# A change to a kernel

A Trainium2 kernel in raw Bass. Each change is traced through the code before it is run; then its result is given, and at the end why.

## The inputs

The reference program's inputs, by name, type and shape:

~~~text
L0_attn_x: float32 [8, 512, 128]
L0_attn_Wq: float32 [128, 128]
L0_attn_bq: float32 [128]
L0_attn_Wk: float32 [128, 128]
L0_attn_bk: float32 [128]
L0_attn_Wv: float32 [128, 128]
L0_attn_bv: float32 [128]
L0_attn_gamma: float32 [128]
L0_attn_beta: float32 [128]
L0_ffn_ln_scale: float32 [128]
L0_ffn_ln_bias: float32 [128]
L0_ffn_attn_w: float32 [128, 128]
L0_ffn_attn_b: float32 [128]
L0_ffn_gate_w: float32 [8, 128]
L0_ffn_w1: float32 [8, 128, 512]
L0_ffn_b1: float32 [8, 512]
L0_ffn_w2: float32 [8, 512, 128]
L0_ffn_b2: float32 [8, 128]
L0_ffn_next_w: float32 [128, 128]
L0_ffn_next_b: float32 [128]
~~~

## The kernel

This version passes the check below. Parts that the changes do not touch are left out, as marked.

~~~python
from contextlib import ExitStack
import concourse.bass as bass
from concourse import mybir
F32 = mybir.dt.float32
BF16 = mybir.dt.bfloat16
I32 = mybir.dt.int32
ALU = mybir.AluOpType
ACT = mybir.ActivationFunctionType
AX = mybir.AxisListType
P = 128
B, T, C = 8, 512, 128
HEADS, DH = 16, 8
E, HID = 8, 512
MB = 2
NT = B * T // P
TB = T // P
STEPS = B // MB
MT = NT // MB
GROUPS = ((0, 2 * TB), (2 * TB, NT - 2 * TB))
EC = T // 2
HC = HID // P
G = 4
NG = HEADS // G
PARTS = 3
VW = DH + 1
SPLIT = PARTS * PARTS * DH
MROW = SPLIT
BIG = 2.0 ** 100
SCALE = float(DH) ** -0.5
RSQRT_SEED = 0x5F3759DF
TOP12 = -4096
class Tokens:
    def __init__(self, eng):
        self.eng, self.counts = eng, {}
    def next(self, sem, n=1):
        key = id(sem)
        count = self.counts.get(key, (sem, 0))[1] + n
        self.counts[key] = (sem, count)
        return count
    def settle(self):
        for sem, count in self.counts.values():
            self.eng.sem_inc(sem, -count)
        self.counts = {}
def rsqrt_newton(link, dve, y, t, a, steps):
    link(dve.tensor_scalar(t.bitcast(I32), a.bitcast(I32), 1, None, ALU.logical_shift_right))
    link(dve.tensor_scalar(y.bitcast(I32), t.bitcast(I32), -1, RSQRT_SEED, ALU.mult, ALU.add))
    for _ in range(steps):
        link(dve.tensor_tensor(t, y, y, ALU.mult))
        link(dve.tensor_tensor(t, t, a, ALU.mult))
        link(dve.tensor_scalar(t, t, -0.5, 1.5, ALU.mult, ALU.add))
        link(dve.tensor_tensor(y, y, t, ALU.mult))
def row_sum(link, add, total, s16, s8, s4, s2, src):
    link(add(s16, src[:, :, 0:16], src[:, :, 16:32], ALU.add))
    for k in range(2, 8):
        link(add(s16, s16, src[:, :, 16 * k:16 * k + 16], ALU.add))
    v = s16.rearrange("p n (a b l) -> p n a b l", a=2, b=2)
    link(add(s8, v[:, :, :, 0, :], v[:, :, :, 1, :], ALU.add))
    link(add(s4, s8[:, :, 0, :], s8[:, :, 1, :], ALU.add))
    v = s4.rearrange("p n (a b) -> p n a b", b=2)
    link(add(s2, v[:, :, :, 0], v[:, :, :, 1], ALU.add))
    link(add(total, s2[:, :, 0], s2[:, :, 1], ALU.add))
def build(nc, x, wq, wk, wv, wattn, wnext, w1, w2, cols, rows, out):
    with ExitStack() as ctx:
        build_program(nc, ctx, x, wq, wk, wv, wattn, wnext, w1, w2, cols, rows, out)
def build_program(nc, ctx, x, wq, wk, wv, wattn, wnext, w1, w2, cols, rows, out):
    def sb(name, shape, dt=F32, where=ctx):
        return where.enter_context(nc.sbuf_tensor(name, shape, dt))
    def sem(name):
        return ctx.enter_context(nc.semaphore(name))
    x_tiles = x.rearrange("b (n p) c -> p (b n) c", p=P)
    out_tiles = out.rearrange("b (n p) c -> p (b n) c", p=P)
    parts_dram = nc.dram_tensor("parts_scratch", (B, 2, PARTS, DH, HEADS, T), BF16, kind="Internal").ap()
    mask_dram = nc.dram_tensor("mask_scratch", (NT, P), BF16, kind="Internal").ap()
    x_all = sb("x_all", [P, NT, C])
    xn_all = sb("xn_all", [P, NT, C])
    gate_all = sb("gate_all", [P, NT, C])
    v_all = sb("v_all", [P, NT, HEADS * VW])
    zero_all = sb("zero_all", [P, NT])
    live_all = sb("live_all", [P, NT])
    ones_b = sb("ones_b", [PARTS, T], BF16)
    ident = sb("ident", [P, P])
    ident_b = sb("ident_b", [P, P], BF16)
    causal = sb("causal", [P, P], BF16)
    causalT = sb("causalT", [P, P], BF16)
    rows_sb = sb("rows_sb", [P, 4, C])
    banks = ctx.enter_context(nc.psum_tensor("banks", [P, 8, 512], F32))
    with ExitStack() as one:
        def s1(name, shape, dt=F32):
            return sb(name, shape, dt, one)
        wq_sb, wk_sb, wv_sb = s1("wq_sb", [P, C]), s1("wk_sb", [P, C]), s1("wv_sb", [P, C])
        wattn_sb, wnext_sb = s1("wattn_sb", [P, C]), s1("wnext_sb", [P, C])
        w1_sb = s1("w1_sb", [P, E, HID])
        w2_sb = s1("w2_sb", [P, E, HC, C])
        cols_sb = s1("cols_sb", [P, cols.shape[1]])
        bq, bk, ln_scale, ln_bias, attn_b = (cols_sb[:, k:k + 1] for k in range(5))
        b2 = [cols_sb[:, 5 + e:6 + e] for e in range(E)]
        b1 = [[cols_sb[:, 5 + E + HC * e + j:6 + E + HC * e + j] for j in range(HC)] for e in range(E)]
# ... lines 98 to 100 left out
        bias_rows = s1("bias_rows", [P, 2, C], BF16)
        s16, s8, s4 = s1("s16", [P, NT, 16]), s1("s8", [P, NT, 2, 4]), s1("s4", [P, NT, 4])
        s2 = s1("s2", [P, NT, 2])
        win = s1("win", [P, NT, 4])
        small = s1("small", [P, 16, NT])
        cen = s1("cen", [P, NT, C])
        work = s1("work", [P, NT, C])
        quo = s1("quo", [P, TB, C])
        qhi = s1("qhi", [P, TB, C])
        qlo = s1("qlo", [P, TB, C])
        xn_st = s1("xn_st", [P, STEPS, TB, C])
        xl_st = s1("xl_st", [P, STEPS, TB, C])
        norm2 = s1("norm2", [P, STEPS, 2, TB])
        xnT = s1("xnT", [P, 2, T])
        xlT = s1("xlT", [P, T])
        xaP = s1("xaP", [P, T])
        xaT = s1("xaT", [P, T])
        hid = s1("hid", [P, 2, HC, EC])
# ... lines 119 to 121 left out
        parts = s1("parts", [P, 2, PARTS, T], BF16)
        gel = s1("gel", [P, T])
        tah = s1("tah", [P, T])
        mask_b = s1("mask_b", [P, NT], BF16)
        maskT = s1("maskT", [NT, P], BF16)
        TRX, TRL, QB, KB, VB, XB, H0B = range(7)
        x_in = [sem(f"x_in{k}") for k in range(len(GROUPS))]
        rows_in, bias_ready = sem("rows_in"), sem("bias_ready")
        var_ready, pool_self = sem("var_ready"), sem("pool_self")
        w_in, w_ffn_in = sem("w_in"), sem("w_ffn_in")
        blank, consts = sem("blank"), sem("consts")
        dve_self, act_self = sem("dve_self"), sem("act_self")
        xn_ready, sums_ready = sem("xn_ready"), sem("sums_ready")
        xl_ready, xn_kept = sem("xl_ready"), [sem(f"xn_kept{n}") for n in range(STEPS)]
        keep_ready = sem("keep_ready")
        norm_free = sem("norm_free")
        trx_done, trl_done = sem("trx_done"), sem("trl_done")
        q_done, k_done, v_done = sem("q_done"), sem("k_done"), sem("v_done")
        xa_done, h_done, eo_done, next_done = sem("xa_done"), sem("h_done"), sem("eo_done"), sem("next_done")
        xnT_ready, xlT_ready = sem("xnT_ready"), sem("xlT_ready")
        split_ready, mid_ready = sem("split_ready"), sem("mid_ready")
        xaP_ready, hid_ready, eoT_ready = sem("xaP_ready"), sem("hid_ready"), sem("eoT_ready")
        tah_ready, vb_free = sem("tah_ready"), sem("vb_free")
        rest_ready, low_ready = sem("rest_ready"), sem("low_ready")
        xaT_ready, gate_done = sem("xaT_ready"), sem("gate_done")
        parts_out = [sem("q_parts_out"), sem("k_parts_out")]
        mask_ready, maskT_done, maskT_ready, mask_out = (sem(n) for n in (
# ... lines 149 to 166 left out
        with nc.Block() as block:
            @block.sync
            def _(sp):
                for k, (t0, n) in enumerate(GROUPS):
                    sp.dma_start(x_all[:, t0:t0 + n, :], x_tiles[:, t0:t0 + n, :]).then_inc(x_in[k], 16)
                    if k == 0:
                        sp.dma_start(rows_sb[:, :, :],
                                     rows.unsqueeze(0).broadcast_to([P, 4, C])).then_inc(rows_in, 16)
                    if k == 1:
                        for dst, src in ((wq_sb, wq), (wk_sb, wk), (wattn_sb, wattn), (wv_sb, wv), (wnext_sb, wnext)):
                            sp.dma_start(dst[:, :], src).then_inc(w_in, 16)
                        sp.dma_start(cols_sb[:, :], cols).then_inc(w_in, 16)
# ... lines 179 to 181 left out
                with sp.Fori(0, MB) as m:
                    tok = Tokens(sp)
                    for n in range(STEPS):
                        sp.wait_ge(keep_ready, tok.next(keep_ready))
                        sp.dma_start(xn_all[:, bass.ds(m * MT + TB * n, TB), :], xn_st[:, n]).then_inc(xn_kept[n], 16)
                        for o in range(2):
                            sp.wait_ge(low_ready, tok.next(low_ready))
                            for k in range(PARTS):
                                dst = parts_dram[bass.ds(m * STEPS + n, 1), o, k].rearrange("b d h t -> (b h) d t")
                                sp.dma_start(dst, parts[:, o, k, :]).then_inc(parts_out[o], 16)
                    tok.settle()
                sp.wait_ge(maskT_ready, 1)
                sp.dma_start(mask_dram, maskT[:, :]).then_inc(mask_out, 16)
                sp.wait_ge(mask_out, 16)
            @block.gpsimd
            def _(pool):
                pool.memset(ident[:, :], 0.0).then_inc(blank, 1)
                pool.memset(ident_b[:, :], 0.0).then_inc(blank, 1)
                pool.memset(causal[:, :], 0.0).then_inc(blank, 1)
# ... lines 201 to 204 left out
                pool.wait_ge(blank, 7)
                for t in (ident, ident_b):
                    pool.affine_select(out=t[:, :], in_=t[:, :], compare_op=ALU.not_equal, fill=1.0, base=0,
                                       pattern=[[-1, P]], channel_multiplier=1).then_inc(blank, 1)
# ... lines 209 to 213 left out
                pool.wait_ge(blank, 12)
                pool.sem_inc(consts, 2)
                pool.sem_inc(gate_done, 1)
                chain = [0]
                def link(ins):
                    chain[0] += 1
                    ins.then_inc(pool_self, 1)
                    pool.wait_ge(pool_self, chain[0])
# ... lines 222 to 227 left out
                for p in range(PARTS):
                    on_p = slice(32 * p, 32 * p + 1)
                    link(pool.tensor_copy(bias_rows[on_p, :, :], bias_part[on_p, p]))
                pool.sem_inc(bias_ready, 1)
                pool.wait_ge(x_in[1], 16)
                variances(link, pool, GROUPS[1])
                pool.sem_inc(var_ready, 1)
                def rows3(t):
                    return t[:, :].rearrange("p (n c) -> p n c", c=C)
                def attended_rows(tok, n):
                    pool.wait_ge(xaP_ready, tok.next(xaP_ready))
                    pool.tensor_tensor(xaT[:, :], xaP[:, :], xnT[:, n % 2, :], ALU.add).then_inc(xaT_ready, 1)
                def gate(tok, m, n):
                    pool.wait_ge(tah_ready, tok.next(tah_ready))
                    pool.tensor_tensor(tah[:, :], tah[:, :], gel[:, :], ALU.mult).then_inc(blank, 1)
                    pool.wait_ge(blank, 1)
                    pool.sem_inc(blank, -1)
                    pool.tensor_tensor(gate_all[:, bass.ds(m * (STEPS * TB) + n * TB, TB), :],
                                       rows3(tah), rows3(gel), ALU.add).then_inc(gate_done, 1)
                pool.sem_inc(blank, -12)
                with pool.Fori(0, MB) as m:
                    tok = Tokens(pool)
                    for n in range(STEPS):
                        if n > 0:
                            attended_rows(tok, n)
                        for o in range(2):
                            pool.wait_ge(split_ready, tok.next(split_ready))
                            pool.tensor_tensor(rest[:, o, :], full[:, o, :], parts[:, o, 0, :],
                                               ALU.subtract).then_inc(rest_ready, 1)
                        if n == 0:
                            attended_rows(tok, n)
                        else:
                            gate(tok, m, n - 1)
                        for o in range(2):
                            pool.wait_ge(mid_ready, tok.next(mid_ready))
                            pool.tensor_tensor(parts[:, o, 2, :], rest[:, o, :], parts[:, o, 1, :],
                                               ALU.subtract).then_inc(low_ready, 1)
                    gate(tok, m, STEPS - 1)
                    tok.settle()
            @block.vector
            def _(dve):
                chain = [0]
                def link(ins):
                    chain[0] += 1
                    ins.then_inc(dve_self, 1)
                    dve.wait_ge(dve_self, chain[0])
                tt = dve.tensor_tensor
                def roots(group):
                    at = slice(group[0], group[0] + group[1])
                    a_, y_, t_, s_, sh_, sl_, r_, nr_, rem_ = (v[:, at] for v in (a, y, t, s, sh, sl, r, nr, rem))
                    rsqrt_newton(link, dve, y_, t_, a_, 3)
                    link(tt(s_, a_, y_, ALU.mult))
                    link(dve.tensor_scalar(sh_.bitcast(I32), s_.bitcast(I32), TOP12, None, ALU.bitwise_and))
                    link(tt(sl_, s_, sh_, ALU.subtract))
                    link(tt(t_, sh_, sh_, ALU.mult))
                    link(tt(rem_, a_, t_, ALU.subtract))
                    link(tt(t_, sh_, sl_, ALU.mult))
                    link(dve.scalar_tensor_tensor(out=rem_, in0=t_, scalar=-2.0, in1=rem_, op0=ALU.mult, op1=ALU.add))
                    link(tt(t_, sl_, sl_, ALU.mult))
                    link(tt(rem_, rem_, t_, ALU.subtract))
                    link(tt(t_, rem_, y_, ALU.mult))
                    link(dve.scalar_tensor_tensor(out=s_, in0=t_, scalar=0.5, in1=s_, op0=ALU.mult, op1=ALU.add))
                    link(dve.tensor_scalar(sh_.bitcast(I32), s_.bitcast(I32), TOP12, None, ALU.bitwise_and))
                    link(tt(sl_, s_, sh_, ALU.subtract))
                    link(dve.reciprocal(r_, s_))
                    link(dve.tensor_scalar(nr_, r_, -1.0, None, ALU.mult))
                def quotients(m, n):
                    tiles = slice(m * MT + TB * n, m * MT + TB * n + TB)
                    cu, wu = cen[:, tiles, :], work[:, tiles, :]
                    link(tt(quo[:, :, :], cu, r[:, tiles].unsqueeze(2).broadcast_to([P, TB, C]), ALU.mult))
                    link(dve.tensor_scalar(qhi[:, :, :].bitcast(I32), quo[:, :, :].bitcast(I32), TOP12, None, ALU.bitwise_and))
                    link(tt(qlo[:, :, :], quo[:, :, :], qhi[:, :, :], ALU.subtract))
                    if m > 0:
                        dve.wait_ge(norm_free, n + 1)
                        dve.wait_ge(xn_kept[n], 16)
                    for in0, by, in1, op, dst in (
                            (qhi, sh, cu, ALU.subtract, wu), (qlo, sh, wu, ALU.add, wu),
                            (qhi, sl, wu, ALU.add, wu), (qlo, sl, wu, ALU.add, wu),
                            (wu, nr, quo, ALU.add, xn_st[:, n])):
                        for k in range(TB):
                            at = m * MT + TB * n + k
                            ins = dve.scalar_tensor_tensor(out=dst[:, k, :], in0=in0[:, k, :], scalar=by[:, at:at + 1],
                                                           in1=in1[:, k, :], op0=ALU.mult, op1=op)
                        link(ins)
                    dve.sem_inc(xn_ready, 1)
                    dve.sem_inc(keep_ready, 1)
                def second_roots(group):
                    at = slice(group[0], group[0] + group[1])
                    link(dve.tensor_scalar(v2[:, at], var[:, at], 1.0 / C, None, ALU.mult))
                    link(tt(v2[:, at], v2[:, at], r[:, at], ALU.mult))
                    link(tt(v2[:, at], v2[:, at], r[:, at], ALU.mult))
                    link(dve.tensor_scalar(v2[:, at], v2[:, at], 1e-5, None, ALU.add))
                    rsqrt_newton(link, dve, y2[:, at], t[:, at], v2[:, at], 3)
                def sums(m, n):
                    tiles = slice(m * MT + TB * n, m * MT + TB * n + TB)
                    row_sum(link, tt, rem[:, tiles], s16[:, tiles, :], s8[:, tiles, :, :], s4[:, tiles, :],
                            s2[:, tiles, :], xn_st[:, n])
                    link(dve.scalar_tensor_tensor(out=norm2[:, n, 1], in0=rem[:, tiles], scalar=-1.0 / C,
                                                  in1=y2[:, tiles], op0=ALU.mult, op1=ALU.mult))
                    link(dve.tensor_copy(norm2[:, n, 0], y2[:, tiles]))
                    dve.sem_inc(sums_ready, 1)
                    link(dve.tensor_scalar(zero_all[:, tiles], rem[:, tiles], 0.0, None, ALU.is_equal))
                dve.wait_ge(x_in[0], 16)
                variances(link, dve, GROUPS[0])
                roots(GROUPS[0])
                quotients(0, 0)
                second_roots(GROUPS[0])
                sums(0, 0)
                quotients(0, 1)
                sums(0, 1)
                dve.wait_ge(var_ready, 1)
                roots(GROUPS[1])
                quotients(0, 2)
                second_roots(GROUPS[1])
                sums(0, 2)
                quotients(0, 3)
                sums(0, 3)
                for n in range(STEPS):
                    quotients(1, n)
                    sums(1, n)
                link(dve.tensor_scalar(live_all[:, :], zero_all[:, :], -1.0, 1.0, ALU.mult, ALU.add))
                dve.tensor_scalar(mask_b[:, :], zero_all[:, :], -BIG, None, ALU.mult).then_inc(mask_ready, 1)
            @block.scalar
            def _(act):
                act.wait_ge(w_in, 16 * 6)
                act.wait_ge(consts, 1)
                act.sem_inc(vb_free, 1)
                act.sem_inc(parts_out[0], 16 * PARTS)
                act.sem_inc(parts_out[1], 16 * PARTS)
                with act.Fori(0, MB) as m:
                    tok = Tokens(act)
                    def second_norm(n):
                        act.wait_ge(sums_ready, tok.next(sums_ready))
                        for k in range(TB):
                            ins = act.activation(xl_st[:, n, k, :], xn_st[:, n, k, :], ACT.Identity,
                                                 bias=norm2[:, n, 1, k:k + 1], scale=norm2[:, n, 0, k:k + 1])
                        ins.then_inc(xl_ready, 1)
                    def norm_out(n):
                        act.wait_ge(trx_done, tok.next(trx_done))
                        act.activation(xnT[:, n % 2, :], banks[:, TRX, :], ACT.Copy).then_inc(xnT_ready, 1)
                    def second_out():
                        act.wait_ge(trl_done, tok.next(trl_done))
                        act.activation(xlT[:, :], banks[:, TRL, :], ACT.Identity, bias=ln_bias,
                                       scale=ln_scale).then_inc(xlT_ready, 1)
                    def product_out():
                        act.wait_ge(xa_done, tok.next(xa_done))
                        act.activation(xaP[:, :], banks[:, XB, :], ACT.Identity, bias=attn_b).then_inc(xaP_ready, 1)
                    def gelu_out(n):
                        act.wait_ge(next_done, tok.next(next_done))
                        act.wait_ge(gate_done, tok.next(gate_done))
                        act.activation(gel[:, :], banks[:, VB, :], ACT.Gelu).then_inc(act_self, 1)
                        act.wait_ge(act_self, tok.next(act_self))
                        act.sem_inc(vb_free, 1)
                        if n + 1 < STEPS:
                            product_out()
                        act.activation(tah[:, :], gel[:, :], ACT.Tanh, scale=0.5).then_inc(tah_ready, 1)
                    norm_out(0)
                    for n in range(STEPS):
                        for o, bias, done in ((0, bq, q_done), (1, bk, k_done)):
                            act.wait_ge(done, tok.next(done))
                            act.wait_ge(parts_out[o], tok.next(parts_out[o], 16 * PARTS))
                            act.activation(full[:, o, :], banks[:, QB + o, :], ACT.Relu, bias=bias)
                            act.activation(parts[:, o, 0, :], banks[:, QB + o, :], ACT.Relu,
                                           bias=bias).then_inc(split_ready, 1)
                        act.wait_ge(v_done, tok.next(v_done))
                        at = bass.ds(m * (STEPS * TB) + n * TB, TB)
                        act.activation(v_all[:, at, :].rearrange("p n (h w) -> p n h w", w=VW)[:, :, :, 0:DH],
                                       banks[:, VB, :].rearrange("p (n h d) -> p n h d", n=TB, d=DH),
                                       ACT.Relu).then_inc(vb_free, 1)
                        if n == 0:
                            second_norm(0)
                            second_out()
                            product_out()
                        for h in range(2):
                            bank = H0B if h == 0 else QB
                            for j in range(HC):
                                if j % 2 == 0:
                                    act.wait_ge(h_done, tok.next(h_done))
                                ins = act.activation(hid[:, h, j, :],
                                                     banks[:, bank + j // 2, EC * (j % 2):EC * (j % 2) + EC],
                                                     ACT.Gelu, bias=b1[2 * n + h][j])
                            ins.then_inc(hid_ready, 1)
                            act.wait_ge(rest_ready, tok.next(rest_ready))
                            act.activation(parts[:, h, 1, :], rest[:, h, :], ACT.Copy).then_inc(mid_ready, 1)
                        if n + 1 < STEPS:
                            second_norm(n + 1)
                        act.wait_ge(eo_done, tok.next(eo_done))
                        for h in range(2):
                            ins = act.activation(eoT[:, EC * h:EC * h + EC], banks[:, XB, EC * h:EC * h + EC],
                                                 ACT.Identity, bias=b2[2 * n + h])
                        ins.then_inc(eoT_ready, 1)
                        if n + 1 < STEPS:
                            second_out()
                            norm_out(n + 1)
                        gelu_out(n)
                    tok.settle()
                act.wait_ge(maskT_done, 1)
                act.activation(maskT[:, :], banks[:, TRX, :].bitcast(BF16)[0:NT, 0:P],
                               ACT.Copy).then_inc(maskT_ready, 1)
            @block.tensor
            def _(pe):
                mm = pe.matmul
                pe.wait_ge(w_in, 16 * 6)
                pe.wait_ge(consts, 2)
                with pe.Fori(0, MB) as m:
                    tok = Tokens(pe)
                    def transposes(n, ready, rows_u, bank, done):
                        pe.wait_ge(ready, tok.next(ready))
                        for k in range(TB):
                            ins = pe.transpose(banks[:, bank, P * k:P * k + P], rows_u[:, n, k, :], ident[:, :])
                        ins.then_inc(done, 1)
                    def normed(n):
                        transposes(n, xn_ready, xn_st, TRX, trx_done)
                    def second_normed(n):
                        transposes(n, xl_ready, xl_st, TRL, trl_done)
                    def attn_product():
                        pe.wait_ge(xlT_ready, tok.next(xlT_ready))
                        mm(banks[:, XB, :], wattn_sb[:, :], xlT[:, :], start=True, stop=True).then_inc(xa_done, 1)
                    def bias_first(row):
                        mm(banks[:, VB, :], ones_p[:, :], bias_rows[:, row:row + 1, :].broadcast_to([P, TB, C]),
                           start=True, stop=False)
                    def next_product():
                        pe.wait_ge(eoT_ready, tok.next(eoT_ready))
                        bias_first(1)
                        for k in range(TB):
                            ins = mm(banks[:, VB, P * k:P * k + P], eoT[:, P * k:P * k + P], wnext_sb[:, :],
                                     start=False, stop=(k == TB - 1))
                        ins.then_inc(next_done, 1)
                    normed(0)
                    for n in range(STEPS):
                        xT = xnT[:, n % 2, :]
                        pe.wait_ge(xnT_ready, tok.next(xnT_ready))
                        mm(banks[:, QB, :], wq_sb[:, :], xT, start=True, stop=True).then_inc(q_done, 1)
                        mm(banks[:, KB, :], wk_sb[:, :], xT, start=True, stop=True).then_inc(k_done, 1)
                        pe.wait_ge(vb_free, tok.next(vb_free))
                        if n == 0:
                            pe.wait_ge(bias_ready, 1)
                        bias_first(0)
                        for k in range(TB):
                            ins = mm(banks[:, VB, P * k:P * k + P], xT[:, P * k:P * k + P], wv_sb[:, :],
                                     start=False, stop=(k == TB - 1))
                        ins.then_inc(v_done, 1)
                        if n == 0:
                            second_normed(0)
                            attn_product()
                        pe.wait_ge(xaT_ready, tok.next(xaT_ready))
                        if n == 0:
                            pe.wait_ge(w_ffn_in, 32)
                        for h in range(2):
                            bank = H0B if h == 0 else QB
                            if h == 1:
                                pe.wait_ge(vb_free, tok.next(vb_free))
                            for j in range(HC):
                                ins = mm(banks[:, bank + j // 2, EC * (j % 2):EC * (j % 2) + EC],
                                         w1_sb[:, 2 * n + h, P * j:P * j + P], xaT[:, EC * h:EC * h + EC],
                                         start=True, stop=True)
                                if h == 0 and j == 0:
                                    ins.then_inc(norm_free, 1)
                                if j % 2 == 1:
                                    ins.then_inc(h_done, 1)
                        for h in range(2):
                            pe.wait_ge(hid_ready, tok.next(hid_ready))
                            for j in range(HC):
                                ins = mm(banks[:, XB, EC * h:EC * h + EC], w2_sb[:, 2 * n + h, j, :],
                                         hid[:, h, j, :], start=(j == 0), stop=(j == HC - 1))
                        ins.then_inc(eo_done, 1)
                        if n + 1 < STEPS:
                            second_normed(n + 1)
                            normed(n + 1)
                        next_product()
                        if n + 1 < STEPS:
                            attn_product()
                    tok.settle()
                pe.wait_ge(mask_ready, 1)
                pe.transpose(banks[:, TRX, :].bitcast(BF16)[0:NT, 0:P], mask_b[:, :],
                             ident_b[:, :]).then_inc(maskT_done, 1)
    with ExitStack() as two:
        def s2b(name, shape, dt=F32):
            return sb(name, shape, dt, two)
        STACK = MROW + 1 + PARTS
        UNIT_DMAS = 16 * (PARTS + 3)
        SCHUNKS = ([(3, (h,)) for h in range(G)] + [(2, (h,)) for h in range(G)]
                   + [(1, (0, 1)), (1, (2, 3)), (0, (0, 1)), (0, (2, 3))])
        KCHUNKS = [(TB - 1 - q, heads) for q, heads in SCHUNKS]
        NCH, RING = len(SCHUNKS), 3
        assert NCH % RING == 0
        PT0 = [sum(G * (T - P * i) for i in range(k)) for k in range(TB + 1)]
        qx = s2b("qx", [P, NG, G, T], BF16)
        kx = s2b("kx", [P, NG, G, T], BF16)
        vg = s2b("vg", [P, NG, TB, G * VW])
        pt = s2b("pt", [P, PT0[TB]])
        mx = s2b("mx", [P, 2, G, TB])
        mneg = s2b("mneg", [P, 2, G * TB])
# ... lines 521 to 543 left out
        ot_done, ots_ready, otr_done = sem("ot_done"), sem("ots_ready"), sem("otr_done")
        dve_self, act_self, pool_self = sem("dve_self2"), sem("act_self2"), sem("pool_self2")
        mx_ready, stats_ready, res_free, out_ready, out_stored, out_free = (sem(n) for n in (
            "mx_ready", "stats_ready", "res_free", "out_ready", "out_stored", "out_free"))
        with nc.Block() as block:
            @block.sync
            def _(sp):
# ... lines 551 to 565 left out
                def maxima(tok, g):
                    sp.wait_ge(mT_ready, tok.next(mT_ready))
                    sp.dma_start(qx[MROW + 1:STACK, g].rearrange("p h (n t) -> p (h n) t", t=P),
                                 mT[:, g % 2, :]).then_inc(mrow_in[g % 2], 16)
                def batch(b, first, last):
                    tok = Tokens(sp)
                    for g in range(NG):
                        if g > 0 and not last:
# ... lines 574 to 582 left out
                    if last:
                        store(tok, b)
                    tok.settle()
                def store(tok, b):
                    sp.wait_ge(out_ready, tok.next(out_ready))
                    sp.dma_start(out_tiles[:, bass.ds(b * TB, TB), :], mixed[:, :, :]).then_inc(out_stored, 16)
                    sp.wait_ge(out_stored, tok.next(out_stored, 16))
                    sp.sem_inc(out_free, 1)
                sp.dma_start(qx[MROW:MROW + 1].rearrange("p g h t -> p (g h) t"),
                             ones_b[0:1, :].unsqueeze(1).broadcast_to([1, HEADS, T])).then_inc(ones_in, 16)
                sp.dma_start(kx[MROW + 1:STACK].rearrange("p g h t -> p (g h) t"),
                             ones_b[:, :].unsqueeze(1).broadcast_to([PARTS, HEADS, T])).then_inc(ones_in, 16)
                for g in range(NG):
                    load(0, g)
                tok = Tokens(sp)
                maxima(tok, 0)
                tok.settle()
                batch(0, True, False)
                with sp.Fori(1, B - 1) as b:
                    batch(b, False, False)
                batch(B - 1, False, True)
            @block.gpsimd
            def _(pool):
                pool.sem_inc(out_free, 1)
                tt = pool.tensor_tensor
                def link(ins):
                    ins.then_inc(pool_self, 1)
                    pool.wait_ge(pool_self, 1)
                    pool.sem_inc(pool_self, -1)
                def maxima(tok, u):
                    pool.wait_ge(mx_ready, tok.next(mx_ready))
                    part = [mparts[:, u % 2, p] for p in range(PARTS)]
                    link(pool.tensor_scalar(mneg[:, 0], mx[:, u % 2].rearrange("p h n -> p (h n)"), -1.0, None, ALU.mult))
                    link(pool.tensor_copy(part[0], mneg[:, 0]))
                    link(tt(mneg[:, 1], mneg[:, 0], part[0], ALU.subtract))
                    link(pool.tensor_copy(part[1], mneg[:, 1]))
                    tt(part[2], mneg[:, 1], part[1], ALU.subtract).then_inc(mparts_ready, 1)
                def mix_out(tok, b):
# ... lines 621 to 629 left out
                    link(tt(mix[:, 1], mix[:, 0], y.unsqueeze(2).broadcast_to([P, TB, C]), ALU.mult))
                    pool.sem_inc(res_free, 1)
                    link(tt(mix[:, 0], mix[:, 1], half[:, 0:1, :].broadcast_to([P, TB, C]), ALU.mult))
                    link(tt(mix[:, 1], mix[:, 0], half[:, 1:2, :].broadcast_to([P, TB, C]), ALU.add))
# ... lines 634 to 636 left out
                def batch(b, first, last):
                    tok = Tokens(pool)
                    for g in range(NG):
                        if not (last and g >= NG - 2):
                            maxima(tok, g + 2)
                        if g == 1 and not first:
                            mix_out(tok, b - 1)
                    if last:
                        mix_out(tok, b)
                    tok.settle()
                tok = Tokens(pool)
                for u in range(2):
                    maxima(tok, u)
                tok.settle()
                batch(0, True, False)
                with pool.Fori(1, B - 1) as b:
                    batch(b, False, False)
                batch(B - 1, False, True)
            @block.vector
            def _(dve):
                chain = [0]
                def link(ins):
                    chain[0] += 1
                    ins.then_inc(dve_self, 1)
                    dve.wait_ge(dve_self, chain[0])
                def unlink():
                    dve.sem_inc(dve_self, -chain[0])
                    chain[0] = 0
                tt = dve.tensor_tensor
                def chunk(tok, u, c):
# ... lines 667 to 672 left out
                    if c + 1 < len(SCHUNKS):
                        ins.then_inc(s_free, 1)
                    else:
                        link(ins)
                        dve.sem_inc(s_free, 1)
                        dve.sem_inc(mx_ready, 1)
                def attended(tok, b, g):
                    dve.wait_ge(otr_done, tok.next(otr_done))
                    v = banks[:, MISC, :].rearrange("p (n j w) -> p n j w", n=TB, j=G)
                    link(dve.reciprocal(rec[:, :, :], v[:, :, :, DH]))
                    live = live_all[:, bass.ds(b * TB, TB)].unsqueeze(2).broadcast_to([P, TB, G])
                    link(tt(rec[:, :, :], rec[:, :, :], live, ALU.mult))
                    link(tt(att[:, :, G * DH * g:G * DH * (g + 1)].rearrange("p n (j d) -> p n j d", d=DH),
                            v[:, :, :, 0:DH], rec[:, :, :].unsqueeze(3).broadcast_to([P, TB, G, DH]), ALU.mult))
                    dve.sem_inc(misc_free, 1)
                def batch_stats(tok, b, piece):
                    if piece == 0:
# ... lines 690 to 699 left out
                    if piece == 3:
                        link(dve.tensor_scalar(seed[:, 0], aggr[:, :, 1], 1e-8, None, ALU.add))
                        rsqrt_newton(link, dve, seed[:, 1], bits[:, :], seed[:, 0], 0)
                        dve.sem_inc(stats_ready, 1)
                def batch(b, first, last):
                    tok = Tokens(dve)
                    for g in range(NG):
                        for c in range(NCH):
# ... lines 708 to 721 left out
                    unlink()
                    tok.settle()
                link(dve.tensor_scalar(half[:, :, :], rows_sb[:, 2:4, :], 0.5, None, ALU.mult))
                link(dve.memset(banks[:, OT, :], 0.0))
# ... lines 726 to 739 left out
            def _(act):
                def maxima(tok, u):
                    act.wait_ge(mt_done, tok.next(mt_done))
                    act.activation(mT[:, u % 2, :], banks[:, MISC, :].bitcast(BF16)[0:PARTS * G * TB, 0:P],
                                   ACT.Copy).then_inc(act_self, 1)
                    act.wait_ge(act_self, tok.next(act_self))
                    act.sem_inc(mT_ready, 1)
                    act.sem_inc(misc_free, 1)
                def output(tok):
                    act.wait_ge(ot_done, tok.next(ot_done))
                    act.activation(ots[:, :], banks[:, OT, :], ACT.Copy).then_inc(ots_ready, 1)
                def weights(k, h0, nh):
                    n = T - P * k
                    return pt[:, PT0[k] + h0 * n:PT0[k] + (h0 + nh) * n]
                def batch(b, first, last):
                    tok = Tokens(act)
                    for g in range(NG):
                        for j, (k, heads) in enumerate(KCHUNKS):
# ... lines 758 to 760 left out
                            act.activation(weights(k, heads[0], len(heads)),
                                           banks[:, ST0 + j % RING, 0:(T - P * k) * len(heads)],
                                           ACT.Exp, scale=SCALE).then_inc(exp_done, 1)
                            if j == 2 and not (first and g == 0):
                                output(tok)
# ... lines 766 to 780 left out
            def _(pe):
                mm = pe.matmul
                def chunk(tok, u, c):
                    q, heads = SCHUNKS[c]
                    g, w = u % NG, P * (q + 1)
                    pe.wait_ge(s_free, tok.next(s_free))
                    for i, h in enumerate(heads):
                        o = banks[:, S0 + c % RING, w * i:w * i + w]
                        mm(o, qx[0:MROW + 1, g, h, P * q:P * q + P], kx[0:MROW + 1, g, h, 0:w], start=True, stop=False)
                        ins = mm(o[:, w - P:w], ident_b[:, :], causal[:, :], start=False, stop=True)
                    ins.then_inc(s_done, 1)
                def maxima(tok, u):
                    pe.wait_ge(mparts_ready, tok.next(mparts_ready))
                    pe.wait_ge(misc_free, tok.next(misc_free))
                    pe.transpose(banks[:, MISC, :].bitcast(BF16)[0:PARTS * G * TB, 0:P],
                                 mparts[:, u % 2].rearrange("p a b -> p (a b)"), ident_b[:, :]).then_inc(mt_done, 1)
                def keys(tok, g, j, behind):
                    k, heads = KCHUNKS[j]
                    n = T - P * k
                    pe.wait_ge(exp_done, tok.next(exp_done))
                    for i, h in enumerate(heads):
                        o = banks[:, ST0 + j % RING, n * i:n * i + n]
                        ins = mm(o, kx[0:STACK, g, h, P * k:P * k + P], qx[0:STACK, g, h, P * k:T],
                                 start=True, stop=False)
                        if j == 3 and i == 0 and behind:
                            ins.then_inc(slot_free[(g - 1) % NG], 1)
                        ins = mm(o[:, 0:P], ident_b[:, :], causalT[:, :], start=False, stop=True)
                    ins.then_inc(st_done, 1)
                def values(g, k):
                    n = T - P * k
                    for h in range(G):
                        ins = mm(banks[32 * h:32 * h + VW, OT, P * k:T], vg[:, g, k, VW * h:VW * h + VW],
                                 pt[:, PT0[k] + h * n:PT0[k] + h * n + n], start=(k == 0), stop=(k == TB - 1),
                                 skip_group_check=True)
                    ins.then_inc(ot_done if k == TB - 1 else p_free, 1)
                def outputs(tok):
                    pe.wait_ge(ots_ready, tok.next(ots_ready))
                    pe.wait_ge(misc_free, tok.next(misc_free))
                    for k in range(TB):
                        ins = pe.transpose(banks[:, MISC, P * k:P * k + P], ots[:, P * k:P * k + P], ident[:, :])
                    ins.then_inc(otr_done, 1)
# ... lines 822 to 863 left out
_COLS = ["L0_attn_bq", "L0_attn_bk", "L0_ffn_ln_scale", "L0_ffn_ln_bias", "L0_ffn_attn_b"]
_ROWS = ["L0_attn_bv", "L0_ffn_next_b", "L0_attn_gamma", "L0_attn_beta"]
def kernel(**inputs):
# ... lines 867 to 881 left out
    for name, v in arrays.items():
        v = np.ascontiguousarray(v)
        maps[f"in_{name}_dram"] = v
        args.append(nc.dram_tensor(f"in_{name}_dram", v.shape, mybir.dt.from_np(v.dtype), kind="ExternalInput").ap())
    args.append(nc.dram_tensor("out_0_dram", (B, T, C), F32, kind="ExternalOutput").ap())
# ... lines 887 to 890 left out
~~~

## The check

Each version is built for the chip and then run in the instruction-level simulator with its race detector on. The run must end, and the outputs must be finite and agree with the reference within bounds. A version can fail by a data race, a semaphore race, a deadlock, NaN or inf, wrong values, a read of memory that it has not written, or a refusal by the build. The simulator fills memory that was never written with NaN and refuses most reads of bytes that still belong to an earlier tile.

## Change 1, to the kernel above

~~~diff
--- before.py
+++ after.py
@@ -16,7 +16,7 @@
 TB = T // P
 STEPS = B // MB
 MT = NT // MB
-GROUPS = ((0, 2 * TB), (2 * TB, NT - 2 * TB))
+GROUPS = ((0, 3 * TB), (3 * TB, NT - 3 * TB))
 EC = T // 2
 HC = HID // P
 G = 4
@@ -248,15 +248,12 @@
                 with pool.Fori(0, MB) as m:
                     tok = Tokens(pool)
                     for n in range(STEPS):
-                        if n > 0:
-                            attended_rows(tok, n)
+                        attended_rows(tok, n)
                         for o in range(2):
                             pool.wait_ge(split_ready, tok.next(split_ready))
                             pool.tensor_tensor(rest[:, o, :], full[:, o, :], parts[:, o, 0, :],
                                                ALU.subtract).then_inc(rest_ready, 1)
-                        if n == 0:
-                            attended_rows(tok, n)
-                        else:
+                        if n > 0:
                             gate(tok, m, n - 1)
                         for o in range(2):
                             pool.wait_ge(mid_ready, tok.next(mid_ready))
@@ -333,18 +330,19 @@
                 quotients(0, 0)
                 second_roots(GROUPS[0])
                 sums(0, 0)
-                quotients(0, 1)
-                sums(0, 1)
+                for n in range(1, STEPS - 1):
+                    quotients(0, n)
+                    sums(0, n)
                 dve.wait_ge(var_ready, 1)
                 roots(GROUPS[1])
-                quotients(0, 2)
+                quotients(0, STEPS - 1)
                 second_roots(GROUPS[1])
-                sums(0, 2)
-                quotients(0, 3)
-                sums(0, 3)
+                sums(0, STEPS - 1)
                 for n in range(STEPS):
                     quotients(1, n)
                     sums(1, n)
+                dve.sem_inc(xn_ready, 1)
+                dve.sem_inc(sums_ready, 1)
                 link(dve.tensor_scalar(live_all[:, :], zero_all[:, :], -1.0, 1.0, ALU.mult, ALU.add))
                 dve.tensor_scalar(mask_b[:, :], zero_all[:, :], -BIG, None, ALU.mult).then_inc(mask_ready, 1)
             @block.scalar
@@ -354,34 +352,38 @@
                 act.sem_inc(vb_free, 1)
                 act.sem_inc(parts_out[0], 16 * PARTS)
                 act.sem_inc(parts_out[1], 16 * PARTS)
+                def second_norm(tok, n):
+                    act.wait_ge(sums_ready, tok.next(sums_ready))
+                    for k in range(TB):
+                        ins = act.activation(xl_st[:, n, k, :], xn_st[:, n, k, :], ACT.Identity,
+                                             bias=norm2[:, n, 1, k:k + 1], scale=norm2[:, n, 0, k:k + 1])
+                    ins.then_inc(xl_ready, 1)
+                def norm_out(tok, n):
+                    act.wait_ge(trx_done, tok.next(trx_done))
+                    act.activation(xnT[:, n % 2, :], banks[:, TRX, :], ACT.Copy).then_inc(xnT_ready, 1)
+                def second_out(tok):
+                    act.wait_ge(trl_done, tok.next(trl_done))
+                    act.activation(xlT[:, :], banks[:, TRL, :], ACT.Identity, bias=ln_bias,
+                                   scale=ln_scale).then_inc(xlT_ready, 1)
+                def product_out(tok):
+                    act.wait_ge(xa_done, tok.next(xa_done))
+                    act.activation(xaP[:, :], banks[:, XB, :], ACT.Identity, bias=attn_b).then_inc(xaP_ready, 1)
+                def gelu_out(tok):
+                    act.wait_ge(next_done, tok.next(next_done))
+                    act.wait_ge(gate_done, tok.next(gate_done))
+                    act.activation(gel[:, :], banks[:, VB, :], ACT.Gelu).then_inc(act_self, 1)
+                    act.wait_ge(act_self, tok.next(act_self))
+                    act.sem_inc(vb_free, 1)
+                    product_out(tok)
+                    act.activation(tah[:, :], gel[:, :], ACT.Tanh, scale=0.5).then_inc(tah_ready, 1)
+                tok = Tokens(act)
+                norm_out(tok, 0)
+                second_norm(tok, 0)
+                second_out(tok)
+                product_out(tok)
+                tok.settle()
                 with act.Fori(0, MB) as m:
                     tok = Tokens(act)
-                    def second_norm(n):
-                        act.wait_ge(sums_ready, tok.next(sums_ready))
-                        for k in range(TB):
-                            ins = act.activation(xl_st[:, n, k, :], xn_st[:, n, k, :], ACT.Identity,
-                                                 bias=norm2[:, n, 1, k:k + 1], scale=norm2[:, n, 0, k:k + 1])
-                        ins.then_inc(xl_ready, 1)
-                    def norm_out(n):
-                        act.wait_ge(trx_done, tok.next(trx_done))
-                        act.activation(xnT[:, n % 2, :], banks[:, TRX, :], ACT.Copy).then_inc(xnT_ready, 1)
-                    def second_out():
-                        act.wait_ge(trl_done, tok.next(trl_done))
-                        act.activation(xlT[:, :], banks[:, TRL, :], ACT.Identity, bias=ln_bias,
-                                       scale=ln_scale).then_inc(xlT_ready, 1)
-                    def product_out():
-                        act.wait_ge(xa_done, tok.next(xa_done))
-                        act.activation(xaP[:, :], banks[:, XB, :], ACT.Identity, bias=attn_b).then_inc(xaP_ready, 1)
-                    def gelu_out(n):
-                        act.wait_ge(next_done, tok.next(next_done))
-                        act.wait_ge(gate_done, tok.next(gate_done))
-                        act.activation(gel[:, :], banks[:, VB, :], ACT.Gelu).then_inc(act_self, 1)
-                        act.wait_ge(act_self, tok.next(act_self))
-                        act.sem_inc(vb_free, 1)
-                        if n + 1 < STEPS:
-                            product_out()
-                        act.activation(tah[:, :], gel[:, :], ACT.Tanh, scale=0.5).then_inc(tah_ready, 1)
-                    norm_out(0)
                     for n in range(STEPS):
                         for o, bias, done in ((0, bq, q_done), (1, bk, k_done)):
                             act.wait_ge(done, tok.next(done))
@@ -394,10 +396,6 @@
                         act.activation(v_all[:, at, :].rearrange("p n (h w) -> p n h w", w=VW)[:, :, :, 0:DH],
                                        banks[:, VB, :].rearrange("p (n h d) -> p n h d", n=TB, d=DH),
                                        ACT.Relu).then_inc(vb_free, 1)
-                        if n == 0:
-                            second_norm(0)
-                            second_out()
-                            product_out()
                         for h in range(2):
                             bank = H0B if h == 0 else QB
                             for j in range(HC):
@@ -409,17 +407,15 @@
                             ins.then_inc(hid_ready, 1)
                             act.wait_ge(rest_ready, tok.next(rest_ready))
                             act.activation(parts[:, h, 1, :], rest[:, h, :], ACT.Copy).then_inc(mid_ready, 1)
-                        if n + 1 < STEPS:
-                            second_norm(n + 1)
+                        second_norm(tok, (n + 1) % STEPS)
                         act.wait_ge(eo_done, tok.next(eo_done))
                         for h in range(2):
                             ins = act.activation(eoT[:, EC * h:EC * h + EC], banks[:, XB, EC * h:EC * h + EC],
                                                  ACT.Identity, bias=b2[2 * n + h])
                         ins.then_inc(eoT_ready, 1)
-                        if n + 1 < STEPS:
-                            second_out()
-                            norm_out(n + 1)
-                        gelu_out(n)
+                        second_out(tok)
+                        norm_out(tok, (n + 1) % STEPS)
+                        gelu_out(tok)
                     tok.settle()
                 act.wait_ge(maskT_done, 1)
                 act.activation(maskT[:, :], banks[:, TRX, :].bitcast(BF16)[0:NT, 0:P],
@@ -429,20 +425,25 @@
                 mm = pe.matmul
                 pe.wait_ge(w_in, 16 * 6)
                 pe.wait_ge(consts, 2)
+                def transposes(tok, n, ready, rows_u, bank, done):
+                    pe.wait_ge(ready, tok.next(ready))
+                    for k in range(TB):
+                        ins = pe.transpose(banks[:, bank, P * k:P * k + P], rows_u[:, n, k, :], ident[:, :])
+                    ins.then_inc(done, 1)
+                def normed(tok, n):
+                    transposes(tok, n, xn_ready, xn_st, TRX, trx_done)
+                def second_normed(tok, n):
+                    transposes(tok, n, xl_ready, xl_st, TRL, trl_done)
+                def attn_product(tok):
+                    pe.wait_ge(xlT_ready, tok.next(xlT_ready))
+                    mm(banks[:, XB, :], wattn_sb[:, :], xlT[:, :], start=True, stop=True).then_inc(xa_done, 1)
+                tok = Tokens(pe)
+                normed(tok, 0)
+                second_normed(tok, 0)
+                attn_product(tok)
+                tok.settle()
                 with pe.Fori(0, MB) as m:
                     tok = Tokens(pe)
-                    def transposes(n, ready, rows_u, bank, done):
-                        pe.wait_ge(ready, tok.next(ready))
-                        for k in range(TB):
-                            ins = pe.transpose(banks[:, bank, P * k:P * k + P], rows_u[:, n, k, :], ident[:, :])
-                        ins.then_inc(done, 1)
-                    def normed(n):
-                        transposes(n, xn_ready, xn_st, TRX, trx_done)
-                    def second_normed(n):
-                        transposes(n, xl_ready, xl_st, TRL, trl_done)
-                    def attn_product():
-                        pe.wait_ge(xlT_ready, tok.next(xlT_ready))
-                        mm(banks[:, XB, :], wattn_sb[:, :], xlT[:, :], start=True, stop=True).then_inc(xa_done, 1)
                     def bias_first(row):
                         mm(banks[:, VB, :], ones_p[:, :], bias_rows[:, row:row + 1, :].broadcast_to([P, TB, C]),
                            start=True, stop=False)
@@ -453,7 +454,6 @@
                             ins = mm(banks[:, VB, P * k:P * k + P], eoT[:, P * k:P * k + P], wnext_sb[:, :],
                                      start=False, stop=(k == TB - 1))
                         ins.then_inc(next_done, 1)
-                    normed(0)
                     for n in range(STEPS):
                         xT = xnT[:, n % 2, :]
                         pe.wait_ge(xnT_ready, tok.next(xnT_ready))
@@ -467,9 +467,6 @@
                             ins = mm(banks[:, VB, P * k:P * k + P], xT[:, P * k:P * k + P], wv_sb[:, :],
                                      start=False, stop=(k == TB - 1))
                         ins.then_inc(v_done, 1)
-                        if n == 0:
-                            second_normed(0)
-                            attn_product()
                         pe.wait_ge(xaT_ready, tok.next(xaT_ready))
                         if n == 0:
                             pe.wait_ge(w_ffn_in, 32)
@@ -491,12 +488,10 @@
                                 ins = mm(banks[:, XB, EC * h:EC * h + EC], w2_sb[:, 2 * n + h, j, :],
                                          hid[:, h, j, :], start=(j == 0), stop=(j == HC - 1))
                         ins.then_inc(eo_done, 1)
-                        if n + 1 < STEPS:
-                            second_normed(n + 1)
-                            normed(n + 1)
+                        second_normed(tok, (n + 1) % STEPS)
+                        normed(tok, (n + 1) % STEPS)
                         next_product()
-                        if n + 1 < STEPS:
-                            attn_product()
+                        attn_product(tok)
                     tok.settle()
                 pe.wait_ge(mask_ready, 1)
                 pe.transpose(banks[:, TRX, :].bitcast(BF16)[0:NT, 0:P], mask_b[:, :],
~~~

### Trace

1. Hunks in order.
- GROUPS becomes (0, 12), (12, 20): changes the `x_in` DMA shapes and the slices used by `variances`, `roots` and `second_roots`.
- Pool: `attended_rows` moves first for every n (`xaP_ready`, `xaT`, `xnT`, `xaT_ready`); `gate` is unchanged.
- DVE: steps 0 to 2 use group 0 and step 3 uses group 1; one extra increment each of `xn_ready` and `sums_ready` follows the loop.
- ACT: helpers hoisted; a prologue with its own `Tokens` and `settle` (`trx_done`, `sums_ready`, `trl_done`, `xa_done`); `product_out` becomes unconditional.
- ACT: the n == 0 block is removed.
- ACT: `second_norm`, `second_out` and `norm_out` become unconditional, with index `(n + 1) % STEPS`.
- PE: helpers hoisted; a prologue with `settle` (`xn_ready`, `xl_ready`, `xlT_ready`; banks TRX, TRL, XB).
- PE: `normed(0)` and the n == 0 block are removed; tail calls become unconditional.

2. Constants and groups. NT = 32, TB = 4, STEPS = 4, MT = 16. `quotients(0, n)` uses tiles 4n to 4n+3. So n = 0, 1, 2 cover tiles 0 to 11, which is group 0, and n = 3 covers tiles 12 to 15, in group 1, after `dve.wait_ge(var_ready, 1)` and `roots(GROUPS[1])`. Pool waits on `x_in[1]` before its `variances`. That function is left out and is not judged here.

3. Counts. DVE increments `xn_ready` 8 + 1 = 9 times; PE takes 1 + 2×4 = 9. `sums_ready` is also 9 against 1 + 8. `trx_done`, `trl_done`, `xa_done`, `xl_ready` and `xlT_ready` each have 9 increments and 9 waits. `xnT_ready` and `xaP_ready` get 9 increments against 8 waits, so each ends at 1 with no later wait in this block. No wait lacks its increment by count.

4. The settles. PE's prologue does `xn_ready` −1 after its wait, while DVE keeps incrementing. The value is increments minus consumed, so the wait for `xn_ready >= 1` at m = 0, n = 0 needs DVE's second increment whichever lands first. Each of these semaphores has one producer and one consumer, so the k-th wait maps to the k-th increment.

5. Deadlock across the trip boundary. At m = 0, n = 3, ACT's `second_norm(tok, 0)` needs the fifth `sums_ready`, from `sums(1, 0)`.
- Before it, `quotients(1, 0)` waits on `norm_free >= 1`, given by PE's first w1 matmul at m = 0, n = 0.
- It also waits on `xn_kept[0] >= 16`, given by SP's first store.
- Both come early. `quotients(1, n)` needs `norm_free >= n + 1` from PE step (0, n). `xn_kept[3]` needs the fourth `keep_ready` and `low_ready` of step (0, 2). None of these depends on step (1, 0), so no cycle forms.

6. Pool's new order at n = 0. `attended_rows` needs `xaP_ready` from ACT's prologue, which needs `xa_done` from PE's prologue, which needs `consts >= 2`. Pool gives `consts` before its loop. At (1, 0), `xaP_ready` comes from `product_out` inside `gelu_out` of (0, 3). That call waits on the fourth `gate_done`: the initial increment plus gates 0, 1 and 2. Gate 2 runs in pool step 3, before the final `gate(tok, m, 3)`, which waits on `tah_ready` issued after `product_out`. The chain resolves.

7. Overwrite of `xn_st[:, n]` and `norm2[:, n]` by DVE in trip 1. Are the old readers finished?
- `norm_free` n+1 fires on a matmul behind `xaT_ready` of step n, which follows `xaP_ready`, `xa_done`, `xlT_ready`, `trl_done` and `xl_ready`. That chain covers `second_norm(n)`.
- `normed(n)` completed earlier: PE waited on `xnT_ready`, which follows `trx_done`.
- SP's read is covered by `xn_kept[n]`.

8. Wrapped index. At (0, 3), `normed(tok, 0)` waits for the fifth `xn_ready`, so it reads trip 1's `xn_st[:, 0]`, as intended. `norm_out` writes `xnT[:, 0]`, whose readers belong to step 2. PE's reads of it precede `eo_done`, and pool's read precedes `xaT_ready`, `h_done` and ACT's later waits. At (1, 3), the extra increments release a repeat on `xn_st[:, 0]`, which is written, stable and unused afterwards. `xaP` is rewritten there after pool's read of step 3, ordered through `xaT_ready` and `h_done`.

9. XB at n = 3. `attn_product` now writes XB after ACT's `eoT` reads. `next_product` waits on `eoT_ready` before it, and the later `xlT_ready` wait also follows those reads in ACT's strict FIFO queue. The next w2 write to XB follows `hid_ready`, issued after `product_out`. Both directions are ordered.

10. TRX after the loop. This is the neighbour of the added last calls.
- The writer is `pe.transpose(banks[:, TRX, :].bitcast(BF16)[0:NT, 0:P], mask_b...)`, behind `pe.wait_ge(mask_ready, 1)` only.
- In the passing code the last TRX read was `norm_out(3)` at n = 2, and PE waited for its `xnT_ready` at n = 3.
- Now ACT runs `norm_out(tok, 0)` at (1, 3), reading all of `banks[:, TRX, :]`. Its `xnT_ready` increment is the ninth, the unconsumed one of step 3.

11. Does another wait order that read before the transpose? ACT's order at (1, 3) is the `eoT` copies (`eoT_ready`), then `second_out` (`xlT_ready`), then `norm_out` (`xnT_ready`), then `gelu_out`. PE's last waits are `eoT_ready` in `next_product`, `xlT_ready` in `attn_product`, then `mask_ready`. Both ACT signals come from instructions issued before `norm_out`. `mask_ready` comes from DVE after `sums(1, 3)` and the two extra increments, and it depends on nothing ACT does at (1, 3). The `maskT_done` wait runs the other way: ACT waits for PE, after the read.

12. Following it through. When `xlT_ready` fires, ACT starts its 512-column copy out of bank 0. PE issues the XB matmul, its settle increments, and then the transpose into bank 0, partitions 0 to 31. Nothing orders the read against the write. The Trainium skill, "PSUM — Partial Sum Buffer", states that two engines on one bank and quadrant at once raise a collision error even at different addresses; here the bytes overlap as well. The copied values are unused, but the pair of accesses is unordered on every schedule.

13. Remaining places. `xl_st[:, 0]`, rewritten at n = 3, was read by transposes covered by `trl_done` waits long before. TRL is rewritten only after PE's earlier `xlT_ready` wait. Prologue operands `ident`, `wattn_sb`, `ln_bias` and `attn_b` sit behind the `consts` and `w_in` waits. No tensor grows and no operand type changes. The prologue settles are decrements beside running increments, resolved in step 4.

14. Weighing. Counts balance, no cycle was found, and the wrapped reads see written data. A semaphore objection to the prologue settles would come earlier, but step 4 maps each wait to one increment. The missing order between ACT's last `norm_out` read of TRX and PE's mask transpose into TRX exists on every schedule. The forecast is a data race on PSUM bank TRX at the end of the first block.

Verdict before the run: it fails with a data race (chance of passing: 7 in 100).

### Result

The version failed with a data race.

~~~text
PsumBankConflict: PSUM bank conflict (core 0): PE WRITE(banks) and the earlier Activation READ(banks) both use PSUM bank 0, partitions 0-31, and nothing orders them: the earlier instruction is Activation instruction #212 and engine PE is only synchronized with Activation instructions through #211.
Prior Instruction I-1530 : ACT Activation wait:S[trx_done]>=4 out=[dt.float32@xnT_set:[[1024, 128], [1, 512]]] in=[dt.float32@banks_set:[[4096, 128], [1, 512]], 0, 1, 0] func=ActivationFunctionType.Copy  update:S[xnT_ready]++1
Current Instruction I-1783 :  PE Matmult wait:S[mask_ready]>=1 out=[dt.bfloat16@banks_set:[[8192, 32], [1, 128]]] in=[dt.bfloat16@ident_b_set:[[128, 128], [1, 128]], dt.bfloat16@mask_b_set:[[32, 128], [1, 32]]] start_tensor_calc=True stop_tensor_calc=True is_transpose=True tile_size=(128, 32) tile_position=(0, 0)  update:S[maskT_done]++1
~~~

## Trying a fix

Steps 10 to 12 already found this fault: Activation #212, I-1530, is the last `norm_out` read of bank 0, and PE's mask transpose, I-1783, is ordered only through #211. PE has to take the ninth `xnT_ready` increment before that transpose; after both settles it leaves exactly 1.

~~~diff
--- before.py
+++ after.py
@@ -494,4 +494,5 @@
                         attn_product(tok)
                     tok.settle()
+                pe.wait_ge(xnT_ready, 1)
                 pe.wait_ge(mask_ready, 1)
                 pe.transpose(banks[:, TRX, :].bitcast(BF16)[0:NT, 0:P], mask_b[:, :],
~~~

PE's two trips subtract 4 each from `xnT_ready`, so a value of 1 needs the ninth increment, which rides on the `norm_out` read itself. That read waits only for `trx_done` and earlier ACT work, all issued by PE before the new wait, so no cycle forms. The remaining risk is a semaphore complaint over the prologue settles or a fault hidden at the trip boundary; the passing code already used the same settle pattern. Chance of passing: 88 in 100.

The patched version passed the check.

The run confirms that the new wait removes the conflict and that no second fault fails the check; the patched version was not run on a chip. The patch cures the fault and gives up only the overlap of PE's mask transpose with ACT's last, unused copy. The forecast's "all issued by PE" is false: earlier ACT work also waits for `sums_ready` from DVE, for `rest_ready` and `gate_done` from Pool, and for `parts_out` from SP's DMAs. No cycle follows.

## Why change 1 failed

The deciding rule comes from the message and agrees with the Trainium skill, "PSUM — Partial Sum Buffer": accesses by two engines to one bank and quadrant need an order between them. Before the change, PE's `xnT_ready` wait at n = 3 covered the last TRX read. A chip is exposed too: an overlap raises `PSUM_COLLISION`, and the run then completes with status 1004.

The trace in hindsight. The forecast before the first run was right, by the right cause. Steps 10 and 11 decided it, and they hold. Step 2 left `variances` unjudged because its lines are left out. The patched version keeps the prologue settles, the extra DVE increments, the new groups and the unconsumed ninth `xaP_ready`, so the semaphore objection of step 14 and the doubts weighed in steps 2 to 9 are settled for the simulator. The trace named no second fault, and none showed.

To carry over. When a loop's tail call is made unconditional so that it also runs on the last trip, find the increment that no wait now consumes. Check whether code after the loop reuses a buffer or a PSUM bank that the last call reads or writes, and whether another wait orders the two.
